# A change to a kernel

A Trainium2 kernel in raw Bass for eight cores. Each change is traced through the code before it is run; then its result is given, and at the end why.

## The inputs

From the reference program:

~~~python
kernel_name = 'mk_rec_standalone_d1_rec_r8_981db7'
_drawn_inputs = setup_inputs
def setup_inputs(seed: int=0):
    np.random.seed(seed)
    _w = jnp.asarray
    def _rec_inputs():
        import jax
        import jax.numpy as jnp
        _rk = jax.random.key(seed)
        r_query = -9.80646e-05 + 1.00041 * jax.random.normal(jax.random.fold_in(_rk, 1), (2048, 128), jnp.float32)
        r_keys = -9.97791e-05 + 0.999858 * jax.random.normal(jax.random.fold_in(_rk, 2), (2048, 200, 128), jnp.float32)
        r_mask = jax.random.randint(jax.random.fold_in(_rk, 3), (2048, 200), 0, 2, jnp.int32)
        return (r_query, r_keys, r_mask)
    r_query, r_keys, r_mask = _rec_inputs()
    def _L0_rec_setup():
        import jax, jax.numpy as jnp
        import numpy as np
        EMBED_DIM = 128
        HIDDEN_DIM = 64
        BATCH = 512
        SEQ_LEN = 200
        NEG_INF = -1000000000.0
        key = jax.random.key(seed)
        ks = jax.random.split(key, 9)
        d, h = (EMBED_DIM, HIDDEN_DIM)
        query = jax.random.normal(ks[0], (BATCH, d), dtype=jnp.float32)
        keys = jax.random.normal(ks[1], (BATCH, SEQ_LEN, d), dtype=jnp.float32)
        mask = jax.random.randint(ks[2], (BATCH, SEQ_LEN), 0, 2, dtype=jnp.int32)
        s1 = 1.0 / np.sqrt(4 * d)
        s2 = 1.0 / np.sqrt(h)
        W1 = jax.random.uniform(ks[3], (4 * d, h), jnp.float32, -s1, s1)
        b1 = jax.random.uniform(ks[4], (h,), jnp.float32, -s1, s1)
        W2 = jax.random.uniform(ks[5], (h, h), jnp.float32, -s2, s2)
        b2 = jax.random.uniform(ks[6], (h,), jnp.float32, -s2, s2)
        W3 = jax.random.uniform(ks[7], (h, 1), jnp.float32, -s2, s2)
        b3 = jax.random.uniform(ks[8], (1,), jnp.float32, -s2, s2)
        return {'query': query, 'keys': keys, 'mask': mask, 'W1': W1, 'b1': b1, 'W2': W2, 'b2': b2, 'W3': W3, 'b3': b3}
    _L0_rec_all = _L0_rec_setup()
    _L0_rec_in = {k: v for k, v in _L0_rec_all.items() if k in ('W1', 'b1', 'W2', 'b2', 'W3', 'b3')}
    del _L0_rec_all
    return {'r_query': r_query, 'r_keys': r_keys, 'r_mask': r_mask, 'L0_rec_W1': _L0_rec_in['W1'], 'L0_rec_b1': _L0_rec_in['b1'], 'L0_rec_W2': _L0_rec_in['W2'], 'L0_rec_b2': _L0_rec_in['b2'], 'L0_rec_W3': _L0_rec_in['W3'], 'L0_rec_b3': _L0_rec_in['b3']}
def setup_inputs(seed=0):
    import zlib
    import numpy as np
    out = dict(_drawn_inputs(seed))
    spreads = {}
    factors = {'L0_rec_b1': 8.0, 'L0_rec_b2': 2.989}
    for name, (base, spread) in spreads.items():
        noise = np.random.default_rng([zlib.crc32(name.encode()), seed]).standard_normal(out[name].shape)
        drawn = base * np.exp(spread * noise) if base else spread * noise
        out[name] = jnp.asarray(drawn.astype(out[name].dtype))
    for name, factor in factors.items():
        out[name] = (out[name] * factor).astype(out[name].dtype)
    return out
~~~

## The kernel

This version passes the check below.

~~~python
from contextlib import ExitStack
import numpy as np
import concourse.bass as bass
import concourse.mybir as mybir
from concourse.alu_op_type import AluOpType as ALU
F32 = mybir.dt.float32
BF16 = mybir.dt.bfloat16
I32 = mybir.dt.int32
ACT = mybir.ActivationFunctionType
AX = mybir.AxisListType
P = 128
NCORES = 8
TAKEN = 3e38
B, S, D, H = 2048 // NCORES, 200, 128, 64
CB = 16
NCH = B // CB
STEP = CB // 2
NSTEP = B // STEP
QT = 2 * S
RING = 6
LARGEST = 3.4e38
MASK_AFTER = 5
LOAD = 4
MASK_PARTS, MASK_BEFORE = (0, 3, 7, NCH), (None, 5, 8)
PIECES = [(0, 0, 4), (0, 4, 8), (0, 8, 12), (0, 12, 16), (1, 0, 8), (1, 8, 16)]
PARTS = 3
EXACT = NCH - 2
QUADS, R4 = 4, 4
QUAD_ORDER = (0, 2, 1, 3)
W1_AT, QT_AT, EARLY = 0, 4 * H, 4 * H + B
W2_AT = EARLY
W3_AT, B1_AT, B2_AT, B3_AT = (W2_AT + H + n for n in range(4))
SEL_AT = B3_AT + 1
NOT0_AT, IS2_AT = SEL_AT + R4, SEL_AT + R4 + 1
PARAMS = IS2_AT + 1
WE_ROWS = 128
WE_START = 96
WE_SINGLE = 16
BLOCK = 8
SLICES = (36, 42, 48, 54, 59, 64)
EXACT_AFTER = 8
BURST = 2
BANKS = 4
JUNK = 4
WARM = 7
OUT_PARTS = 2
SOFTMAX_OPS = [[[0], [], []], [[1], [], []], [[], [], []]]
LAST_OPS = [[[], [], [0]], [[], [1], []]]
def softmax_ops(n):
    return LAST_OPS if n == NCH - 1 else SOFTMAX_OPS
def l3_step(n):
    return min(2 * n + 3, NSTEP)
def broadcast_plan():
    units = [(n, u, q) for n in range(NCH) for u in range(2) for q in QUAD_ORDER]
    plan, place = [], 0
    while sum(map(len, plan)) < len(units):
        done = sum(map(len, plan))
        plan.append([k for k in range(done, min(done + BURST, len(units)))
                     if place >= 2 * l3_step(units[k][0]) + 4])
        place += 1
    return units, plan
UNITS, PLAN = broadcast_plan()
LAST_STEP = (len(PLAN) + 1) // 2
def units_at(t, place):
    return PLAN[2 * t + place] if 0 <= 2 * t + place < len(PLAN) else []
def row_of(k, j):
    _, u, q = UNITS[k]
    return STEP * (q // 2) + 4 * j + 2 * u + q % 2
HELPED = [113, 115, 117, 119, 121]
def summed_through(k):
    return 2 * (k + 1 - sum(x <= k for x in HELPED))
def bank_plan():
    plan, last = {}, {bank: None for bank in range(BANKS)}
    def take(use):
        bank = next(iter(last))
        plan[use] = bank, last.pop(bank)
        last[bank] = use
    for t in range(LAST_STEP):
        for n in range(NCH - 1):
            if t == l3_step(n):
                take(("scores", n))
        for k in units_at(t, 0):
            take(("unit", k))
        if t == NSTEP:
            last = {**{BANKS + x: None for x in range(4)}, **last}
            take(("scores", NCH - 1))
        for k in units_at(t, 1):
            take(("unit", k))
    return plan
BANK = bank_plan()
def build_program():
    nc = bass.Bass("TRN2", target_bir_lowering=False)
    keys = nc.dram_tensor("keys", (NCH, D, CB * S), F32, kind="ExternalInput").ap()
    params = nc.dram_tensor("params", (P, PARAMS), F32, kind="ExternalInput").ap()
    mask = nc.dram_tensor("mask", (QUADS * R4 * PARTS, NCH, S), I32, kind="ExternalInput").ap()
    out = nc.dram_tensor("out", (D, B), F32, kind="ExternalOutput").ap()
    with ExitStack() as ctx:
        def sb(name, shape, dt=F32):
            return ctx.enter_context(nc.sbuf_tensor(name, shape, dt))
        def ps(name):
            return ctx.enter_context(nc.psum_tensor(name, [P, 512], F32))
        def sem(name):
            return ctx.enter_context(nc.semaphore(name))
        ring = sb("ring", [P, RING, CB * S])
        we = sb("we", [P, B, H])
        par = sb("par", [P, PARAMS])
        mask_sb = sb("mask_sb", [P, NCH, S], I32)
        w_key = sb("w_key", [P, H])
        w_query = sb("w_query", [P, H])
        w3_sb = sb("w3_sb", [P, 2, 32])
        warm = sb("warm", [P, 512], BF16)
        sel = sb("sel", [P, 2, R4, H], BF16)
        sel_exact = sb("sel_exact", [P, 2, R4, H])
        taken = sb("taken", [P, 2])
        bias1 = sb("bias1", [P, B // 2])
        h1 = sb("h1", [P, 2, 2, QT])
        h2 = sb("h2", [P, 2, 2, 2, QT])
        lim = sb("lim", [P, 2, S], BF16)
        drop = sb("drop", [P, QUADS, 32], BF16)
        sc = sb("sc", [P, 2, S])
        pr = sb("pr", [P, 2, S])
        norm = sb("norm", [P, S])
        rinv = sb("rinv", [P, 2])
        nmax = sb("nmax", [P, 2])
        rsum = sb("rsum", [P, 2])
        high = sb("high", [P, S], BF16)
        rest = sb("rest", [P, S])
        middle = sb("middle", [P, S], BF16)
        parts = sb("parts", [P, 2, S], BF16)
        spare = [we[:, 8 * x:8 * x + 8, :].rearrange("p r h -> p (r h)")[:, 0:QT] for x in range(2 * len(HELPED))]
        help_prob, help_prod = spare[:len(HELPED)], spare[len(HELPED):]
        junk = sb("junk", [P, JUNK, S])
        out_t = sb("out_t", [P, B])
        w4 = par[:, W1_AT + 3 * H:W1_AT + 4 * H]
        q_t = par[:, QT_AT:QT_AT + B]
        w2 = par[:, W2_AT:W2_AT + H]
        ps_1 = [ps("ps_10"), ps("ps_11")]
        ps_2 = [ps("ps_20"), ps("ps_21")]
        ps_b = [ps(f"ps_b{i}") for i in range(BANKS)] + ps_2 + ps_1
        def l2_bank(t, half):
            return (ps_1 if t == NSTEP - 1 else ps_2)[half]
        early_loaded = sem("early_loaded")
        params_loaded = sem("params_loaded")
        mask_loaded = [sem(f"mask_loaded{i}") for i in range(len(MASK_BEFORE))]
        first_keys = [sem(f"first_keys{i}") for i in range(len(PIECES))]
        keys_loaded = [[sem(f"keys_loaded{i}_{x}") for x in range(CB // LOAD)] for i in range(RING)]
        w1_ready = sem("w1_ready")
        w1_copied = sem("w1_copied")
        qw_done = sem("qw_done")
        bias1_ready = sem("bias1_ready")
        cleared = sem("cleared")
        warm_ready = sem("warm_ready")
        mask_cleared = sem("mask_cleared")
        w3_ready = sem("w3_ready")
        sel_cleared = sem("sel_cleared")
        sel_ready = sem("sel_ready")
        taken_ready = sem("taken_ready")
        limits_ready = sem("limits_ready")
        we_rows = sem("we_rows")
        we_scaled = sem("we_scaled")
        we_slice = sem("we_slice")
        l1_done = sem("l1_done")
        relu1_done = sem("relu1_done")
        l2_done = sem("l2_done")
        relu2_done = sem("relu2_done")
        l3_done = sem("l3_done")
        drop_cleared = sem("drop_cleared")
        drop_ready = sem("drop_ready")
        max_ready = sem("max_ready")
        exp_done = sem("exp_done")
        rinv_ready = sem("rinv_ready")
        split = sem("split")
        parts_ready = sem("parts_ready")
        exact_cleared = sem("exact_cleared")
        sel_exact_ready = sem("sel_exact_ready")
        normalised = [sem(f"normalised{n}") for n in range(EXACT, NCH)]
        bc_done = sem("bc_done")
        rows_summed = sem("rows_summed")
        help_copied = sem("help_copied")
        help_product = sem("help_product")
        help_summed = sem("help_summed")
        stored = sem("stored")
        block = ctx.enter_context(nc.Block())
        @block.sync
        def _(sp):
            def load_mask(part):
                n0, n1 = MASK_PARTS[part:part + 2]
                for q in range(QUADS):
                    sp.dma_start(mask_sb[32 * q:32 * q + R4 * PARTS, n0:n1, :],
                                 mask[q * R4 * PARTS:(q + 1) * R4 * PARTS, n0:n1, :]).then_inc(mask_loaded[part], 16)
            sp.dma_start(par[:, 0:EARLY], params[:, 0:EARLY]).then_inc(early_loaded, 16)
            for i, (n, i0, i1) in enumerate(PIECES):
                sp.dma_start(ring[:, n, i0 * S:i1 * S], keys[n][:, i0 * S:i1 * S]).then_inc(first_keys[i], 16)
                if i == MASK_AFTER:
                    sp.wait_ge(mask_cleared, 1)
                    load_mask(0)
            for n in range(PIECES[-1][0] + 1, NCH):
                if n in MASK_BEFORE:
                    load_mask(MASK_BEFORE.index(n))
                for x in range(CB // LOAD):
                    if n >= RING:
                        sp.wait_ge(rows_summed, CB * (n - RING + 1) + LOAD * x)
                    part = slice(x * LOAD * S, (x + 1) * LOAD * S)
                    sp.dma_start(ring[:, n % RING, part], keys[n][:, part]).then_inc(keys_loaded[n % RING][x], 16)
            for part in range(OUT_PARTS):
                rows = slice(part * B // OUT_PARTS, (part + 1) * B // OUT_PARTS)
                sp.wait_ge(rows_summed, summed_through(rows.stop // 2 - 1))
                if rows.stop == B:
                    sp.wait_ge(help_summed, 2 * len(HELPED))
                sp.dma_start(out[:, rows], out_t[:, rows]).then_inc(stored, 16)
            sp.wait_ge(stored, 16 * OUT_PARTS)
        @block.gpsimd
        def _(pool):
            nc.gpsimd.memset(w3_sb[:, :, :], 0.0).then_inc(cleared, 1)
            nc.gpsimd.memset(sel[:, :, :, :], 0.0).then_inc(sel_cleared, 1)
            nc.gpsimd.memset(drop[:, :, :], 0.0).then_inc(drop_cleared, 1)
            nc.gpsimd.memset(mask_sb[:, :, :], 0).then_inc(mask_cleared, 1)
            pool.wait_ge(params_loaded, 16)
            nc.gpsimd.tensor_scalar(taken[:, 0:1], par[:, B3_AT:B3_AT + 1], TAKEN, 1.0, ALU.add, ALU.mult).then_inc(taken_ready, 1)
            nc.gpsimd.tensor_scalar(taken[:, 1:2], par[:, B3_AT:B3_AT + 1], TAKEN, -1.0, ALU.add, ALU.mult).then_inc(taken_ready, 1)
            def weights(h0, h1):
                for h in range(h0, h1):
                    ins = nc.gpsimd.tensor_scalar(we[:, WE_ROWS:, h], q_t[:, WE_ROWS:], w4[:, h:h + 1], w_key[:, h:h + 1],
                                                  ALU.mult, ALU.add)
                if h1 == H:
                    ins.then_inc(we_slice, 1)
            def split_parts(n):
                b = n % 2
                pool.wait_ge(rinv_ready, n + 1)
                if n >= 1:
                    pool.wait_ge(parts_ready, n)
                nc.gpsimd.tensor_scalar(norm[:, :], pr[:, b, :], rinv[:, b:b + 1], 1.0, ALU.mult, ALU.mult).then_inc(split, 1)
                nc.gpsimd.tensor_scalar(high[:, :], pr[:, b, :], rinv[:, b:b + 1], par[:, NOT0_AT:NOT0_AT + 1],
                                        ALU.mult, ALU.mult).then_inc(split, 1)
                pool.wait_ge(split, 4 * n + 2)
                nc.gpsimd.tensor_tensor(rest[:, :], norm[:, :], high[:, :], ALU.add).then_inc(split, 1)
                pool.wait_ge(split, 4 * n + 3)
                nc.gpsimd.tensor_scalar(middle[:, :], rest[:, :], par[:, IS2_AT:IS2_AT + 1], 1.0,
                                        ALU.mult, ALU.mult).then_inc(split, 1)
                pool.wait_ge(split, 4 * n + 4)
                if n >= 2:
                    pool.wait_ge(bc_done, 2 * QUADS * (n - 1))
                nc.gpsimd.tensor_tensor(parts[:, b, :], rest[:, :], middle[:, :], ALU.add).then_inc(parts_ready, 1)
            def normalise(n):
                pool.wait_ge(rinv_ready, n + 1)
                nc.gpsimd.tensor_scalar(norm[:, :], pr[:, n % 2, :], rinv[:, n % 2:n % 2 + 1], 1.0,
                                        ALU.mult, ALU.mult).then_inc(normalised[n - EXACT], 1)
            def products(k):
                x, n = HELPED.index(k), UNITS[k][0]
                pool.wait_ge(help_copied, x + 1)
                for j in range(2):
                    i = row_of(k, j)
                    nc.gpsimd.tensor_tensor(help_prod[x][:, j * S:(j + 1) * S],
                                            help_prob[x][:, j * S:(j + 1) * S],
                                            ring[:, n % RING, i * S:(i + 1) * S], ALU.mult).then_inc(help_product, 1)
            pool.wait_ge(w1_ready, 2)
            done = 0
            for n in range(NCH):
                upto = SLICES[n] if n < len(SLICES) else H
                if done < upto:
                    weights(done, upto)
                done = upto
                if n < EXACT:
                    split_parts(n)
                if n == EXACT_AFTER - 2:
                    nc.gpsimd.memset(sel_exact[:, :, :, :], 0.0).then_inc(exact_cleared, 1)
            normalise(EXACT)
            for k in HELPED:
                products(k)
        @block.scalar
        def _(act):
            act.dma_start(par[:, EARLY:], params[:, EARLY:]).then_inc(params_loaded, 16)
            act.wait_ge(params_loaded, 16)
            act.wait_ge(cleared, 1)
            for u in range(2):
                for j in range(2):
                    ins = nc.scalar.copy(w3_sb[j * H:(j + 1) * H, u, 2 * u + j:2 * u + j + R4 * (PARTS - 1) + 1:R4],
                                         par[j * H:(j + 1) * H, W3_AT:W3_AT + 1].to_broadcast([H, PARTS]))
            ins.then_inc(w3_ready, 1)
            act.wait_ge(qw_done, 1)
            nc.scalar.activation(bias1[:, :], ps_2[0][:, 0:B // 2], ACT.Identity,
                                 bias=par[:, B1_AT:B1_AT + 1]).then_inc(bias1_ready, 1)
            act.wait_ge(sel_cleared, 1)
            for q in range(QUADS):
                rows = slice(32 * q, 32 * (q + 1))
                ins = nc.scalar.copy(sel[rows, q % 2, :, :],
                                     par[rows, SEL_AT:SEL_AT + R4].unsqueeze(2).to_broadcast([32, R4, H]))
            ins.then_inc(sel_ready, 1)
            act.wait_ge(bias1_ready, 1)
            def relu1(t, j):
                k = 2 * t + j
                act.wait_ge(l1_done, k + 1)
                if t >= 2:
                    act.wait_ge(l2_done, 2 * (t - 1))
                for u in range(2):
                    ins = nc.scalar.activation(h1[:, t % 2, j, u * S:(u + 1) * S], ps_1[k % 2][:, u * S:(u + 1) * S],
                                               ACT.Relu, bias=bias1[:, 2 * k + u:2 * k + u + 1])
                ins.then_inc(relu1_done, 1)
            def relu2(t, half):
                n = t // 2
                act.wait_ge(l2_done, 2 * t + half + 1)
                if n >= 2:
                    act.wait_ge(l3_done, n - 1)
                nc.scalar.activation(h2[:, n % 2, t % 2, half, :], l2_bank(t, half)[:, 0:QT], ACT.Relu,
                                     bias=par[:, B2_AT:B2_AT + 1]).then_inc(relu2_done, 1)
            def exps(n):
                act.wait_ge(max_ready, n + 1)
                if n >= 2:
                    act.wait_ge(parts_ready, n - 1)
                nc.scalar.activation(pr[:, n % 2, 0:S], sc[:, n % 2, :], ACT.Exp, bias=nmax[:, n % 2:n % 2 + 1], scale=-1.0,
                                     accum_out=rsum[:, n % 2:n % 2 + 1]).then_inc(exp_done, 1)
            def drops():
                act.wait_ge(drop_cleared, 1)
                for q in range(QUADS):
                    rows = slice(32 * q, 32 * (q + 1))
                    ins = nc.scalar.mul(drop[rows, q, 0:R4 * PARTS].rearrange("p (x r) -> p x r", x=PARTS),
                                        par[rows, SEL_AT:SEL_AT + R4].unsqueeze(1).to_broadcast([32, PARTS, R4]),
                                        par[rows, IS2_AT:IS2_AT + 1])
                ins.then_inc(drop_ready, 1)
            def limits(n):
                if n == 0:
                    act.wait_ge(taken_ready, 2)
                if n in MASK_PARTS:
                    act.wait_ge(mask_loaded[MASK_PARTS.index(n)], 16 * QUADS)
                if n >= 2:
                    act.wait_ge(l3_done, n - 1)
                nc.scalar.activation(lim[:, n % 2, :], mask_sb[:, n, :], ACT.Relu, scale=taken[:, 1:2],
                                     bias=taken[:, 0:1]).then_inc(limits_ready, 1)
            def normalise(n):
                act.wait_ge(rinv_ready, n + 1)
                act.wait_ge(parts_ready, EXACT)
                nc.scalar.mul(rest[:, :], pr[:, n % 2, :], rinv[:, n % 2:n % 2 + 1]).then_inc(normalised[n - EXACT], 1)
            def help_copy(k):
                x = HELPED.index(k)
                act.wait_ge(bc_done, k + 1)
                nc.scalar.copy(help_prob[x], ps_b[BANK["unit", k][0]][:, 0:2 * S]).then_inc(help_copied, 1)
            def help_sum(k):
                x = HELPED.index(k)
                for j in range(2):
                    act.wait_ge(help_product, 2 * x + j + 1)
                    r = CB * UNITS[k][0] + row_of(k, j)
                    product = help_prod[x][:, j * S:(j + 1) * S]
                    nc.scalar.activation(product, product, ACT.Copy, accum_out=out_t[:, r:r + 1]).then_inc(help_summed, 1)
            for t in range(NSTEP):
                relu1(t, 0)
                if t == 0:
                    drops()
                relu1(t, 1)
                if t == l3_step(0) - 1:
                    limits(0)
                if t >= 1:
                    for n in range(NCH - 1):
                        if t == l3_step(n):
                            limits(n + 1)
                            exps(n)
                    relu2(t - 1, 0)
                    relu2(t - 1, 1)
            relu2(NSTEP - 1, 0)
            relu2(NSTEP - 1, 1)
            help_copy(113)
            exps(NCH - 1)
            normalise(NCH - 1)
            help_copy(115)
            help_sum(113)
            help_copy(117)
            help_sum(115)
            help_copy(119)
            help_sum(117)
            help_copy(121)
            help_sum(119)
            help_sum(121)
        @block.tensor
        def _(pe):
            pe.wait_ge(warm_ready, 1)
            for _ in range(WARM):
                pe.matmul(ps_b[0][:, :], warm[:, 0:P], warm[:, :], start=True, stop=True)
            pe.wait_ge(w1_ready, 2)
            for half in range(2):
                mm = pe.matmul(ps_2[0][half * H:(half + 1) * H, 0:B // 2], w_query[:, :], q_t[:, half:B:2],
                               start=True, stop=True)
            mm.then_inc(qw_done, 1)
            pe.wait_ge(params_loaded, 16)
            def layer1(t, j):
                k, n = 2 * t + j, t // 2
                i0 = 4 * k % CB
                if n <= PIECES[-1][0]:
                    for i, piece in enumerate(PIECES):
                        if piece[:2] == (n, i0):
                            pe.wait_ge(first_keys[i], 16)
                else:
                    pe.wait_ge(keys_loaded[n % RING][i0 // LOAD], 16 * (n // RING + (n % RING > PIECES[-1][0])))
                if 4 * k < WE_SINGLE:
                    pe.wait_ge(we_rows, k + 1)
                elif 4 * k < WE_ROWS and 4 * k % BLOCK == 0:
                    pe.wait_ge(we_rows, k + BLOCK // 4)
                elif 4 * k == WE_ROWS:
                    pe.wait_ge(we_slice, 1)
                if k >= 2:
                    pe.wait_ge(relu1_done, k - 1)
                for u in range(2):
                    for half in range(2):
                        r = 4 * k + 2 * u + half
                        i = r % CB
                        mm = pe.matmul(ps_1[k % 2][half * H:(half + 1) * H, u * S:(u + 1) * S], we[:, r, :],
                                       ring[:, n % RING, i * S:(i + 1) * S], start=True, stop=True)
                mm.then_inc(l1_done, 1)
            def layer2(t):
                pe.wait_ge(relu1_done, 2 * t + 2)
                for half in range(2):
                    if 1 <= t < NSTEP - 1:
                        pe.wait_ge(relu2_done, 2 * (t - 1) + half + 1)
                    for j in range(2):
                        mm = pe.matmul(l2_bank(t, half)[j * H:(j + 1) * H, 0:QT], w2[half * H:(half + 1) * H, :],
                                       h1[half * H:(half + 1) * H, t % 2, j, :], start=True, stop=True)
                    mm.then_inc(l2_done, 1)
            def free_bank(use, number):
                bank, former = BANK[use, number]
                if former and former[0] == "scores":
                    pe.wait_ge(max_ready, former[1] + 1)
                elif former and former[1] in HELPED:
                    pe.wait_ge(help_copied, HELPED.index(former[1]) + 1)
                elif former:
                    pe.wait_ge(rows_summed, summed_through(former[1]))
                elif bank == BANKS - 1:
                    pe.wait_ge(we_rows, WE_ROWS // 4)
                return ps_b[bank]
            def layer3(n):
                pe.wait_ge(relu2_done, 4 * (n + 1))
                if n == 0:
                    pe.wait_ge(w3_ready, 1)
                    pe.wait_ge(drop_ready, 1)
                pe.wait_ge(limits_ready, n + 1)
                bank = free_bank("scores", n)
                for q in range(QUADS):
                    pe.matmul(bank[32 * q:32 * (q + 1), 0:S], drop[:, q, :], lim[:, n % 2, :],
                              start=True, stop=False)
                for u in range(2):
                    for q in range(QUADS):
                        mm = pe.matmul(bank[32 * q:32 * (q + 1), 0:S], w3_sb[:, u, :],
                                       h2[:, n % 2, q // 2, q % 2, u * S:(u + 1) * S], start=False, stop=u == 1)
                mm.then_inc(l3_done, 1)
            def broadcast(units):
                for k in units:
                    if k == 0:
                        pe.wait_ge(sel_ready, 1)
                    n = UNITS[k][0]
                    if k % (2 * QUADS) == 0 and n < EXACT:
                        pe.wait_ge(parts_ready, n + 1)
                    elif k % (2 * QUADS) == 0:
                        pe.wait_ge(normalised[n - EXACT], 1)
                        pe.wait_ge(sel_exact_ready, QUADS)
                    formers = [BANK["unit", x][1] for x in units if x >= k]
                    if not (formers[0] and formers[-1] and formers[0][0] == formers[-1][0] == "unit" and len(formers) > 1
                            and HELPED[0] > formers[-1][1] > formers[0][1]):
                        free_bank("unit", k)
                for j in range(2):
                    for k in units:
                        n, u, q = UNITS[k]
                        pair = slice(64 * (q // 2), 64 * (q // 2 + 1))
                        one, probs = (sel, parts[pair, n % 2, :]) if n < EXACT else (sel_exact, (norm, rest)[n - EXACT][pair, :])
                        for half in range(2):
                            mm = pe.matmul(ps_b[BANK["unit", k][0]][half * H:(half + 1) * H, j * S:(j + 1) * S],
                                           one[pair, q % 2, 2 * u + j, :], probs, start=True, stop=True)
                        if j == 1:
                            mm.then_inc(bc_done, 1)
            for t in range(LAST_STEP):
                if t < NSTEP:
                    layer1(t, 0)
                    layer1(t, 1)
                for n in range(NCH - 1):
                    if t == l3_step(n):
                        layer3(n)
                if t == NSTEP - 1:
                    layer2(t - 1)
                    broadcast(units_at(t, 0))
                    layer2(t)
                    broadcast(units_at(t, 1))
                elif t == NSTEP:
                    broadcast(units_at(t, 0))
                    layer3(NCH - 1)
                    broadcast(units_at(t, 1))
                else:
                    broadcast(units_at(t, 0))
                    if 1 <= t < NSTEP:
                        layer2(t - 1)
                    broadcast(units_at(t, 1))
        @block.vector
        def _(dve):
            nc.vector.memset(warm[:, :], 0.0).then_inc(warm_ready, 1)
            dve.wait_ge(early_loaded, 16)
            w1 = [par[:, W1_AT + n * H:W1_AT + (n + 1) * H] for n in range(4)]
            w_key_ps = ps_b[BANKS - 1][:, 0:H]
            w4_ps = ps_b[BANKS - 1][:, H:2 * H]
            nc.vector.tensor_tensor(w_key_ps, w1[1], w1[2], ALU.subtract).then_inc(w1_copied, 1)
            nc.vector.tensor_copy(w4_ps, w4).then_inc(w1_copied, 1)
            nc.vector.tensor_tensor(w_query[:, :], w1[0], w1[2], ALU.add).then_inc(w1_ready, 1)
            nc.vector.tensor_tensor(w_key[:, :], w1[1], w1[2], ALU.subtract).then_inc(w1_ready, 1)
            dve.wait_ge(w1_copied, 2)
            def weights(k):
                for r in range(4 * k, 4 * k + 4):
                    ins = nc.vector.scalar_tensor_tensor(out=we[:, r, :], in0=w4, scalar=q_t[:, r:r + 1],
                                                         in1=w_key_ps,
                                                         op0=ALU.mult, op1=ALU.add)
                ins.then_inc(we_rows, 1)
            def block(r):
                return we[:, r:r + BLOCK, :]
            def scale(r):
                nc.vector.tensor_tensor(block(r), w4_ps.unsqueeze(1).to_broadcast([P, BLOCK, H]),
                                        q_t[:, r:r + BLOCK].unsqueeze(2).to_broadcast([P, BLOCK, H]),
                                        ALU.mult).then_inc(we_scaled, 1)
            def shift(r):
                dve.wait_ge(we_scaled, (r - WE_SINGLE) // BLOCK + 1)
                nc.vector.tensor_tensor(block(r), block(r), w_key_ps.unsqueeze(1).to_broadcast([P, BLOCK, H]),
                                        ALU.add).then_inc(we_rows, BLOCK // 4)
            def blocks(r0, r1):
                scale(r0)
                for r in range(r0, r1, BLOCK):
                    if r + BLOCK < r1:
                        scale(r + BLOCK)
                    shift(r)
            for k in range(WE_SINGLE // 4):
                weights(k)
            blocks(WE_SINGLE, WE_START)
            later = {6: (WE_START, WE_START + BLOCK), 7: (WE_START + BLOCK, WE_ROWS)}
            def exact_selection(q):
                if q == 0:
                    dve.wait_ge(exact_cleared, 1)
                rows = slice(32 * q, 32 * (q + 1))
                nc.vector.tensor_scalar(sel_exact[rows, q % 2, :, :],
                                        par[rows, SEL_AT:SEL_AT + R4].unsqueeze(2).to_broadcast([32, R4, H]),
                                        par[rows, IS2_AT:IS2_AT + 1], -1.0, ALU.mult, ALU.mult).then_inc(sel_exact_ready, 1)
            def softmax(n, op):
                b = n % 2
                if op == 0:
                    if EXACT_AFTER <= n < EXACT_AFTER + QUADS:
                        exact_selection(n - EXACT_AFTER)
                    dve.wait_ge(l3_done, n + 1)
                    if n >= 2:
                        dve.wait_ge(exp_done, n - 1)
                    nc.vector.tensor_scalar(sc[:, b, :], ps_b[BANK["scores", n][0]][:, 0:S], -1.0, LARGEST, ALU.mult, ALU.min,
                                            accum_out=nmax[:, b:b + 1]).then_inc(max_ready, 1)
                else:
                    dve.wait_ge(exp_done, n + 1)
                    nc.vector.reciprocal(rinv[:, b:b + 1], rsum[:, b:b + 1]).then_inc(rinv_ready, 1)
            def sum_rows(k):
                n = UNITS[k][0]
                bank = ps_b[BANK["unit", k][0]]
                dve.wait_ge(bc_done, k + 1)
                for j in range(2):
                    m = summed_through(k) - 2 + j
                    i = row_of(k, j)
                    if m >= JUNK:
                        dve.wait_ge(rows_summed, m - JUNK + 1)
                    nc.vector.scalar_tensor_tensor(
                        out=junk[:, m % JUNK, :], in0=ring[:, n % RING, i * S:(i + 1) * S],
                        scalar=1.0, in1=bank[:, j * S:(j + 1) * S], op0=ALU.mult, op1=ALU.mult,
                        accum_out=out_t[:, CB * n + i:CB * n + i + 1]).then_inc(rows_summed, 1)
            def softmax_at(place, x):
                for n in range(NCH):
                    since = place - 2 * l3_step(n)
                    for op in softmax_ops(n)[since][x] if 0 <= since < len(softmax_ops(n)) else []:
                        softmax(n, op)
            for t in range(LAST_STEP):
                for place in range(2):
                    ks = units_at(t, place)
                    for x in range(BURST + 1):
                        softmax_at(2 * t + place, x)
                        if x < len(ks) and ks[x] not in HELPED:
                            sum_rows(ks[x])
                    if 2 * t + place in later:
                        blocks(*later[2 * t + place])
    return nc
def kernel(r_query, r_keys, r_mask, L0_rec_W1, L0_rec_b1, L0_rec_W2, L0_rec_b2, L0_rec_W3, L0_rec_b3):
    from concourse.bass_utils import run_bass_kernel_spmd
    query, keys, mask = (np.asarray(a) for a in (r_query, r_keys, r_mask))
    w1, b1, w2, b2, w3, b3 = (np.asarray(a) for a in (L0_rec_W1, L0_rec_b1, L0_rec_W2, L0_rec_b2, L0_rec_W3, L0_rec_b3))
    place = np.arange(P) % 32
    sel = ((place[:, None] % R4 == np.arange(R4)) & (place[:, None] < R4 * PARTS)).astype(np.float32)
    not0 = np.where(place >= R4, -1.0, 0.0).astype(np.float32)[:, None]
    is2 = np.where(place >= 2 * R4, -1.0, 0.0).astype(np.float32)[:, None]
    w1_cols = w1.reshape(4, D, H).transpose(1, 0, 2).reshape(D, 4 * H)
    twice = [np.concatenate([a, a], axis=0) for a in (w2, w3.reshape(H, 1), b1.reshape(H, 1), b2.reshape(H, 1))]
    b3_col = np.repeat(b3.reshape(1, 1), P, axis=0)
    in_maps = []
    for core in range(NCORES):
        rows = slice(core * B, (core + 1) * B)
        keys_t = np.ascontiguousarray(keys[rows].reshape(NCH, CB, S, D).transpose(0, 3, 1, 2)).reshape(NCH, D, CB * S)
        params = np.concatenate([w1_cols, query[rows].T, *twice, b3_col, sel, not0, is2], axis=1)
        m = mask[rows].reshape(NCH, 2, 2, 2, 2, S).transpose(1, 4, 3, 2, 0, 5).reshape(QUADS, 1, R4, NCH, S)
        m = np.concatenate([m] * PARTS, axis=1).reshape(QUADS * PARTS * R4, NCH, S)
        in_maps.append({"keys": keys_t, "params": np.ascontiguousarray(params),
                        "mask": np.ascontiguousarray(m)})
    nc = build_program()
    res = run_bass_kernel_spmd(nc, in_maps, core_ids=list(range(NCORES)))
    return np.concatenate([res.results[core]["out"].T for core in range(NCORES)], axis=0)
~~~

## The check

Each version is built for the chip and then run in the instruction-level simulator with its race detector on. The run must end, and the outputs must be finite and agree with the reference within bounds. A version can fail by a data race, a semaphore race, a deadlock, NaN or inf, wrong values, a read of memory that it has not written, or a refusal by the build. The simulator fills memory that was never written with NaN and refuses most reads of bytes that still belong to an earlier tile.

## Change 1, to the kernel above

~~~diff
--- before.py
+++ after.py
@@ -44,48 +44,56 @@
 JUNK = 4
 WARM = 7
 OUT_PARTS = 2
-SOFTMAX_OPS = [[[0], [], []], [[1], [], []], [[], [], []]]
-LAST_OPS = [[[], [], [0]], [[], [1], []]]
+POOL_LIMITS = 8
+SOFTMAX_OPS = [[[0], [1], []]]
+LAST_OPS = {NCH - 2: [[[0], [], [1]]], NCH - 1: [[[0], [], [1]]]}
 def softmax_ops(n):
-    return LAST_OPS if n == NCH - 1 else SOFTMAX_OPS
-def l3_step(n):
-    return min(2 * n + 3, NSTEP)
+    return LAST_OPS.get(n, SOFTMAX_OPS)
+def l3_place(n):
+    return {NCH - 2: 61, NCH - 1: 65}.get(n, 4 * (n + 1) + 3)
+def first_place(n):
+    return 4 * (n + 2) + 2 if n < EXACT else 0
 def broadcast_plan():
     units = [(n, u, q) for n in range(NCH) for u in range(2) for q in QUAD_ORDER]
     plan, place = [], 0
     while sum(map(len, plan)) < len(units):
         done = sum(map(len, plan))
         plan.append([k for k in range(done, min(done + BURST, len(units)))
-                     if place >= 2 * l3_step(units[k][0]) + 4])
+                     if place >= first_place(units[k][0])])
         place += 1
     return units, plan
 UNITS, PLAN = broadcast_plan()
-LAST_STEP = (len(PLAN) + 1) // 2
-def units_at(t, place):
-    return PLAN[2 * t + place] if 0 <= 2 * t + place < len(PLAN) else []
+LAST_PLACE = len(PLAN)
+def units_at(place):
+    return PLAN[place] if place < len(PLAN) else []
 def row_of(k, j):
     _, u, q = UNITS[k]
     return STEP * (q // 2) + 4 * j + 2 * u + q % 2
-HELPED = [113, 115, 117, 119, 121]
+HELPED = [105, 108, 111, 114, 117, 120, 122]
 def summed_through(k):
     return 2 * (k + 1 - sum(x <= k for x in HELPED))
 def bank_plan():
-    plan, last = {}, {bank: None for bank in range(BANKS)}
-    def take(use):
+    plan, layers, units = {}, {BANKS + x: None for x in (2, 3, 1, 0)}, {bank: None for bank in range(BANKS)}
+    def take(last, use):
         bank = next(iter(last))
         plan[use] = bank, last.pop(bank)
         last[bank] = use
-    for t in range(LAST_STEP):
-        for n in range(NCH - 1):
-            if t == l3_step(n):
-                take(("scores", n))
-        for k in units_at(t, 0):
-            take(("unit", k))
-        if t == NSTEP:
-            last = {**{BANKS + x: None for x in range(4)}, **last}
-            take(("scores", NCH - 1))
-        for k in units_at(t, 1):
-            take(("unit", k))
+    for place in range(LAST_PLACE):
+        c, x = divmod(place, 4)
+        if x == 0 and c < NCH:
+            for k in range(4 * c, 4 * c + 4):
+                take(layers, ("layer1", k))
+        for n in range(NCH):
+            if place == l3_place(n):
+                take(layers, ("scores", n))
+        if place == 4 * NCH:
+            units = {**layers, **units}
+            layers = units
+        for k in units_at(place):
+            take(units, ("unit", k))
+        if x < 2 and c < NCH:
+            for half in range(2):
+                take(layers, ("layer2", 4 * c + 2 * x + half))
     return plan
 BANK = bank_plan()
 def build_program():
@@ -137,8 +145,8 @@
         ps_1 = [ps("ps_10"), ps("ps_11")]
         ps_2 = [ps("ps_20"), ps("ps_21")]
         ps_b = [ps(f"ps_b{i}") for i in range(BANKS)] + ps_2 + ps_1
-        def l2_bank(t, half):
-            return (ps_1 if t == NSTEP - 1 else ps_2)[half]
+        def bank_of(use, number):
+            return ps_b[BANK[use, number][0]]
         early_loaded = sem("early_loaded")
         params_loaded = sem("params_loaded")
         mask_loaded = [sem(f"mask_loaded{i}") for i in range(len(MASK_BEFORE))]
@@ -156,6 +164,7 @@
         sel_ready = sem("sel_ready")
         taken_ready = sem("taken_ready")
         limits_ready = sem("limits_ready")
+        pool_limits = sem("pool_limits")
         we_rows = sem("we_rows")
         we_scaled = sem("we_scaled")
         we_slice = sem("we_slice")
@@ -241,6 +250,12 @@
                 if n >= 2:
                     pool.wait_ge(bc_done, 2 * QUADS * (n - 1))
                 nc.gpsimd.tensor_tensor(parts[:, b, :], rest[:, :], middle[:, :], ALU.add).then_inc(parts_ready, 1)
+            def limits(n):
+                if n == POOL_LIMITS:
+                    pool.wait_ge(mask_loaded[-1], 16 * QUADS)
+                pool.wait_ge(l3_done, n - 1)
+                nc.gpsimd.tensor_scalar(lim[:, n % 2, :], mask_sb[:, n, :], 0, taken[:, 0:1],
+                                        ALU.is_equal, ALU.mult).then_inc(pool_limits, 1)
             def normalise(n):
                 pool.wait_ge(rinv_ready, n + 1)
                 nc.gpsimd.tensor_scalar(norm[:, :], pr[:, n % 2, :], rinv[:, n % 2:n % 2 + 1], 1.0,
@@ -262,10 +277,13 @@
                 done = upto
                 if n < EXACT:
                     split_parts(n)
+                if POOL_LIMITS <= n + 2 < NCH:
+                    limits(n + 2)
                 if n == EXACT_AFTER - 2:
                     nc.gpsimd.memset(sel_exact[:, :, :, :], 0.0).then_inc(exact_cleared, 1)
+            products(105)
             normalise(EXACT)
-            for k in HELPED:
+            for k in HELPED[1:]:
                 products(k)
         @block.scalar
         def _(act):
@@ -293,7 +311,7 @@
                 if t >= 2:
                     act.wait_ge(l2_done, 2 * (t - 1))
                 for u in range(2):
-                    ins = nc.scalar.activation(h1[:, t % 2, j, u * S:(u + 1) * S], ps_1[k % 2][:, u * S:(u + 1) * S],
+                    ins = nc.scalar.activation(h1[:, t % 2, j, u * S:(u + 1) * S], bank_of("layer1", k)[:, u * S:(u + 1) * S],
                                                ACT.Relu, bias=bias1[:, 2 * k + u:2 * k + u + 1])
                 ins.then_inc(relu1_done, 1)
             def relu2(t, half):
@@ -301,7 +319,7 @@
                 act.wait_ge(l2_done, 2 * t + half + 1)
                 if n >= 2:
                     act.wait_ge(l3_done, n - 1)
-                nc.scalar.activation(h2[:, n % 2, t % 2, half, :], l2_bank(t, half)[:, 0:QT], ACT.Relu,
+                nc.scalar.activation(h2[:, n % 2, t % 2, half, :], bank_of("layer2", 2 * t + half)[:, 0:QT], ACT.Relu,
                                      bias=par[:, B2_AT:B2_AT + 1]).then_inc(relu2_done, 1)
             def exps(n):
                 act.wait_ge(max_ready, n + 1)
@@ -341,34 +359,36 @@
                     r = CB * UNITS[k][0] + row_of(k, j)
                     product = help_prod[x][:, j * S:(j + 1) * S]
                     nc.scalar.activation(product, product, ACT.Copy, accum_out=out_t[:, r:r + 1]).then_inc(help_summed, 1)
-            for t in range(NSTEP):
-                relu1(t, 0)
-                if t == 0:
-                    drops()
-                relu1(t, 1)
-                if t == l3_step(0) - 1:
-                    limits(0)
-                if t >= 1:
-                    for n in range(NCH - 1):
-                        if t == l3_step(n):
-                            limits(n + 1)
-                            exps(n)
-                    relu2(t - 1, 0)
-                    relu2(t - 1, 1)
-            relu2(NSTEP - 1, 0)
-            relu2(NSTEP - 1, 1)
-            help_copy(113)
+            for c in range(NCH):
+                if c >= 2:
+                    exps(c - 2)
+                for g in range(4):
+                    relu1(2 * c + g // 2, g % 2)
+                    if c == g == 0:
+                        drops()
+                    if g == 1 and 1 <= c <= POOL_LIMITS:
+                        limits(c - 1)
+                for t in (2 * c, 2 * c + 1):
+                    for half in range(2):
+                        relu2(t, half)
+                    if t == 2 * NCH - 2:
+                        exps(NCH - 2)
+            help_copy(105)
+            help_sum(105)
+            help_copy(108)
             exps(NCH - 1)
             normalise(NCH - 1)
-            help_copy(115)
-            help_sum(113)
+            help_copy(111)
+            help_sum(108)
+            help_copy(114)
+            help_sum(111)
             help_copy(117)
-            help_sum(115)
-            help_copy(119)
+            help_sum(114)
+            help_copy(120)
             help_sum(117)
-            help_copy(121)
-            help_sum(119)
-            help_sum(121)
+            help_copy(122)
+            help_sum(120)
+            help_sum(122)
         @block.tensor
         def _(pe):
             pe.wait_ge(warm_ready, 1)
@@ -395,41 +415,48 @@
                     pe.wait_ge(we_rows, k + BLOCK // 4)
                 elif 4 * k == WE_ROWS:
                     pe.wait_ge(we_slice, 1)
-                if k >= 2:
-                    pe.wait_ge(relu1_done, k - 1)
+                bank = free_bank("layer1", k)
                 for u in range(2):
                     for half in range(2):
                         r = 4 * k + 2 * u + half
                         i = r % CB
-                        mm = pe.matmul(ps_1[k % 2][half * H:(half + 1) * H, u * S:(u + 1) * S], we[:, r, :],
+                        mm = pe.matmul(bank[half * H:(half + 1) * H, u * S:(u + 1) * S], we[:, r, :],
                                        ring[:, n % RING, i * S:(i + 1) * S], start=True, stop=True)
                 mm.then_inc(l1_done, 1)
             def layer2(t):
                 pe.wait_ge(relu1_done, 2 * t + 2)
                 for half in range(2):
-                    if 1 <= t < NSTEP - 1:
-                        pe.wait_ge(relu2_done, 2 * (t - 1) + half + 1)
+                    bank = free_bank("layer2", 2 * t + half)
                     for j in range(2):
-                        mm = pe.matmul(l2_bank(t, half)[j * H:(j + 1) * H, 0:QT], w2[half * H:(half + 1) * H, :],
+                        mm = pe.matmul(bank[j * H:(j + 1) * H, 0:QT], w2[half * H:(half + 1) * H, :],
                                        h1[half * H:(half + 1) * H, t % 2, j, :], start=True, stop=True)
                     mm.then_inc(l2_done, 1)
             def free_bank(use, number):
                 bank, former = BANK[use, number]
                 if former and former[0] == "scores":
                     pe.wait_ge(max_ready, former[1] + 1)
+                elif former and former[0] == "layer1":
+                    pe.wait_ge(relu1_done, former[1] + 1)
+                elif former and former[0] == "layer2":
+                    pe.wait_ge(relu2_done, former[1] + 1)
                 elif former and former[1] in HELPED:
                     pe.wait_ge(help_copied, HELPED.index(former[1]) + 1)
                 elif former:
                     pe.wait_ge(rows_summed, summed_through(former[1]))
                 elif bank == BANKS - 1:
                     pe.wait_ge(we_rows, WE_ROWS // 4)
+                elif bank == BANKS:
+                    pe.wait_ge(bias1_ready, 1)
                 return ps_b[bank]
             def layer3(n):
                 pe.wait_ge(relu2_done, 4 * (n + 1))
                 if n == 0:
                     pe.wait_ge(w3_ready, 1)
                     pe.wait_ge(drop_ready, 1)
-                pe.wait_ge(limits_ready, n + 1)
+                if n < POOL_LIMITS:
+                    pe.wait_ge(limits_ready, n + 1)
+                else:
+                    pe.wait_ge(pool_limits, n - POOL_LIMITS + 1)
                 bank = free_bank("scores", n)
                 for q in range(QUADS):
                     pe.matmul(bank[32 * q:32 * (q + 1), 0:S], drop[:, q, :], lim[:, n % 2, :],
@@ -463,27 +490,17 @@
                                            one[pair, q % 2, 2 * u + j, :], probs, start=True, stop=True)
                         if j == 1:
                             mm.then_inc(bc_done, 1)
-            for t in range(LAST_STEP):
-                if t < NSTEP:
-                    layer1(t, 0)
-                    layer1(t, 1)
-                for n in range(NCH - 1):
-                    if t == l3_step(n):
+            for place in range(LAST_PLACE):
+                c, x = divmod(place, 4)
+                if x == 0 and c < NCH:
+                    for g in range(4):
+                        layer1(2 * c + g // 2, g % 2)
+                for n in range(NCH):
+                    if place == l3_place(n):
                         layer3(n)
-                if t == NSTEP - 1:
-                    layer2(t - 1)
-                    broadcast(units_at(t, 0))
-                    layer2(t)
-                    broadcast(units_at(t, 1))
-                elif t == NSTEP:
-                    broadcast(units_at(t, 0))
-                    layer3(NCH - 1)
-                    broadcast(units_at(t, 1))
-                else:
-                    broadcast(units_at(t, 0))
-                    if 1 <= t < NSTEP:
-                        layer2(t - 1)
-                    broadcast(units_at(t, 1))
+                broadcast(units_at(place))
+                if x < 2 and c < NCH:
+                    layer2(2 * c + x)
         @block.vector
         def _(dve):
             nc.vector.memset(warm[:, :], 0.0).then_inc(warm_ready, 1)
@@ -521,7 +538,7 @@
             for k in range(WE_SINGLE // 4):
                 weights(k)
             blocks(WE_SINGLE, WE_START)
-            later = {6: (WE_START, WE_START + BLOCK), 7: (WE_START + BLOCK, WE_ROWS)}
+            later = {11: (WE_START, WE_START + BLOCK), 12: (WE_START + BLOCK, WE_ROWS)}
             def exact_selection(q):
                 if q == 0:
                     dve.wait_ge(exact_cleared, 1)
@@ -537,7 +554,7 @@
                     dve.wait_ge(l3_done, n + 1)
                     if n >= 2:
                         dve.wait_ge(exp_done, n - 1)
-                    nc.vector.tensor_scalar(sc[:, b, :], ps_b[BANK["scores", n][0]][:, 0:S], -1.0, LARGEST, ALU.mult, ALU.min,
+                    nc.vector.tensor_scalar(sc[:, b, :], bank_of("scores", n)[:, 0:S], -1.0, LARGEST, ALU.mult, ALU.min,
                                             accum_out=nmax[:, b:b + 1]).then_inc(max_ready, 1)
                 else:
                     dve.wait_ge(exp_done, n + 1)
@@ -557,18 +574,17 @@
                         accum_out=out_t[:, CB * n + i:CB * n + i + 1]).then_inc(rows_summed, 1)
             def softmax_at(place, x):
                 for n in range(NCH):
-                    since = place - 2 * l3_step(n)
+                    since = place - l3_place(n)
                     for op in softmax_ops(n)[since][x] if 0 <= since < len(softmax_ops(n)) else []:
                         softmax(n, op)
-            for t in range(LAST_STEP):
-                for place in range(2):
-                    ks = units_at(t, place)
-                    for x in range(BURST + 1):
-                        softmax_at(2 * t + place, x)
-                        if x < len(ks) and ks[x] not in HELPED:
-                            sum_rows(ks[x])
-                    if 2 * t + place in later:
-                        blocks(*later[2 * t + place])
+            for place in range(LAST_PLACE):
+                ks = units_at(place)
+                for x in range(BURST + 1):
+                    softmax_at(place, x)
+                    if x < len(ks) and ks[x] not in HELPED:
+                        sum_rows(ks[x])
+                if place in later:
+                    blocks(*later[place])
     return nc
 def kernel(r_query, r_keys, r_mask, L0_rec_W1, L0_rec_b1, L0_rec_W2, L0_rec_b2, L0_rec_W3, L0_rec_b3):
     from concourse.bass_utils import run_bass_kernel_spmd
~~~

### Trace

1. The hunks, in order.
- Constants: `POOL_LIMITS = 8`; new `SOFTMAX_OPS`, `LAST_OPS`, `l3_place`, `first_place`; places replace half-steps.
- `HELPED` grows to seven units from 105; `spare` then covers 14 slices of `we`.
- `bank_plan` keeps two dicts: layers (banks 6, 7, 5, 4) and units (banks 0 to 3), merged at place 64.
- `bank_of` replaces `l2_bank`; new semaphore `pool_limits`.
- Pool: `limits(n)` writes `lim`; `products(105)` moves ahead of `normalise`.
- ACT: chunk loop, `exps(c - 2)`, `limits(c - 1)`, a new tail.
- PE: `free_bank` guards layer 1, layer 2, scores and units; the loop runs over places.
- DVE: `later` moves from keys 6, 7 to 11, 12; the loop runs over places.

2. The plan by hand. `first_place(0) = 4 * (0 + 2) + 2 = 10`. Place 10 gets units 0, 1; place 11 gets 2, 3; place 12 gets 4, 5. Chunk n starts at place 4n+10 and has four places, so the plan is contiguous through chunk 13 (62 to 65). Chunks 14 and 15 follow at 66 to 73, and `LAST_PLACE` is 74. Scores: `l3_place(0)` = 7, `l3_place(1)` = 11, `l3_place(13)` = 59, then 61 and 65.

3. Bank order against PE order. At each place the plan takes layer1, scores, units, layer2; PE issues `layer1`, `layer3`, `broadcast`, `layer2`. The indices agree: k = 4c+g, and `2 * t + half` = 4c+2x+half. Layer1 k = 0 to 3 take banks 6, 7, 5, 4. Bank 4 held the query product read by ACT; `elif bank == BANKS: pe.wait_ge(bias1_ready, 1)` closes that.

4. Pool `limits`. Former value: Relu(mask·(−T) + T), that is T for mask 0 and 0 for mask 1. New value: `(mask == 0) * taken[:, 0:1]`, the same. All operands are in SBUF, as the Trainium skill's PSUM page requires of GpSimd. For n = 8, `l3_done >= 7` means `layer3(6)` has finished with `lim[0]`. `taken` and `mask_sb` reach Pool by ordered chains: `taken_ready` goes through ACT, `limits_ready` and PE to `l3_done`, and `mask_loaded[-1]` covers chunks 7 to 15. Calls cover n = 8 to 15, matching `n - POOL_LIMITS + 1`. This closes.

5. ACT order. `relu1` for t waits `l2_done` at 2(t−1), issued by PE in an earlier place. `limits(0)` is at c = 1 and `layer3(0)` at place 7. `exps(0)` is at c = 2, while DVE's op 1 for chunk 0 is at place 7: ACT reaches `exps(0)` after chunk 1's relu2, whose layer 2 is at places 4 and 5. No cycle is found there.

6. The first use of unit bank 3. The units dict starts as 0, 1, 2, 3, all with `None`, and `take` pops the first. Unit 0 takes bank 0, unit 1 bank 1, unit 2 bank 2, unit 3 bank 3. Scores no longer draw from this dict before the merge. So unit 3, at place 11, has `(3, None)`. In `free_bank`:
`elif bank == BANKS - 1: pe.wait_ge(we_rows, WE_ROWS // 4)`
BANKS − 1 = 3 and WE_ROWS // 4 = 32. The wait is there because DVE reads `w_key_ps` and `w4_ps` from this bank. Is 32 reached in time?

7. Counting `we_rows`. Only DVE increments it. `weights(k)` for k = 0 to 3 gives 4. `blocks(WE_SINGLE, WE_START)` covers rows 16 to 96, ten blocks at `BLOCK // 4` = 2, giving 20. The total before the place loop is 24. The rest comes from `later`:
`later = {11: (WE_START, WE_START + BLOCK), 12: (WE_START + BLOCK, WE_ROWS)}`
Key 11 adds one block (26), and key 12 adds three blocks (32). So 32 is reached only at the end of DVE's place 12.

8. What DVE does before that. At each place the body is:
`for x in range(BURST + 1): softmax_at(place, x)`, then `sum_rows(ks[x])`, and only afterwards `if place in later: blocks(*later[place])`.
At place 11, x = 0: op 0 for chunk 1 waits `l3_done >= 2`. PE issues `layer3(1)` at place 11 before the broadcast, so that can pass. Next is `sum_rows(2)`, with `dve.wait_ge(bc_done, 2 + 1)`. Units 0 and 1 have given `bc_done` = 2. Unit 2 must be broadcast before DVE can go on.

9. What PE does at place 11. It calls `broadcast([2, 3])`. The first loop does the waits for every unit in the burst. For both, `formers` is `[None, None]`, so the `if not (...)` condition is true and `free_bank` runs for each. Unit 2 on bank 2 has no wait. Unit 3 on bank 3 waits `we_rows >= 32`. The matmuls are in a second loop, `for j in range(2): for k in units:`, after all the waits. Unit 2's matmuls and its `mm.then_inc(bc_done, 1)` therefore stand behind unit 3's wait on PE's in-order stream.

10. Can anything break the cycle? PE waits for `we_rows` 32 and DVE stands at `bc_done` 3 with `we_rows` at 24. `bc_done` is incremented only in `broadcast`. Pool and ACT touch neither semaphore. Even if unit 2 were issued separately, `sum_rows(3)` would need unit 3, still before the first `later` block. With keys 6 and 7 all 32 counts came before the first unit's place; with keys 11 and 12 they do not. The cycle is independent of timing.

11. Could PE stop earlier? Layer 1 through c = 2 has k up to 11 and waits `we_rows` at most 10 at its block boundary, below 24. `broadcast([0, 1])` needs `parts_ready` 1: `split_parts(0)` needs `rinv_ready` 1, from DVE's place 7, x = 1, where there are no units. That passes, so both engines arrive at place 11.

12. Remaining places, briefly. The ring waits reach at most 16·10+12 = 172 rows, all before the first helped unit. Seven helped units use `we` rows 0 to 111, consumed by layer 1 by k = 27, long before chunk 13. In the tail, `help_copy(105)`, `help_sum(105)` and `products(105)` follow in a workable order. None of these is reached.

13. Weighing. The deadlock at place 11 is certain on every schedule and comes before any output is stored. No earlier race or illegal operand was found. The forecast is that the run stops, with PE waiting on `we_rows` for bank 3 and DVE waiting on `bc_done` for unit 2.

Verdict before the run: it deadlocks (chance of passing: 3 in 100).

### Result

The version deadlocked.

~~~text
DeadlockException: Deadlock detected!
simulate(): machine quiescent with 5 timeline(s) still parked — deadlock:
  Core 0: DVE waits for PE, PE waits for DVE.
  Core 0: DVE is stuck at I-2550 (EventSemaphore, just before kernel.py:571): bc_done (Sem167) is 2 and must be >= 3. PE I-1180 (Matmult, kernel.py:489) would add 1, but comes 6 instructions after I-1174, where PE is stuck; 125 more instructions would add to it.
  Core 0: PE is stuck at I-1174 (EventSemaphore, just before kernel.py:489): we_rows (Sem148) is 24 and must be >= 32. DVE I-2564 (TensorTensor, kernel.py:530) would add 2, but comes 14 instructions after I-2550, where DVE is stuck; 3 more instructions would add to it.
  Core 0: ACT is stuck at I-536 (EventSemaphore, just before kernel.py:314): l1_done (Sem151) is 12 and must be >= 13. PE I-1189 (Matmult, kernel.py:423) would add 1, but comes 15 instructions after I-1174, where PE is stuck; 51 more instructions would add to it.
  Core 0: PL is stuck at I-229 (EventSemaphore, just before kernel.py:241): rinv_ready (Sem160) is 1 and must be >= 2. DVE I-2556 (Reciprocal, kernel.py:561) would add 1, but comes 6 instructions after I-2550, where DVE is stuck; 14 more instructions would add to it.
  Core 0: SP is stuck at I-78 (EventSemaphore, just before kernel.py:213): rows_summed (Sem168) is 4 and must be >= 16. DVE I-2552 (TensorScalarPtr, kernel.py:571) would add 1, but comes 2 instructions after I-2550, where DVE is stuck; 237 more instructions would add to it.
~~~

## Trying a fix

Steps 6 to 10 found this fault: PE's wait for `we_rows` (24, needs 32) is bank 3's guard for unit 3, and DVE's wait for `bc_done` (2, needs 3) is `sum_rows(2)`, ahead of the `later` blocks at places 11 and 12. Those blocks must precede place 11.

~~~diff
--- before.py
+++ after.py
@@ -539,5 +539,5 @@
                 weights(k)
             blocks(WE_SINGLE, WE_START)
-            later = {11: (WE_START, WE_START + BLOCK), 12: (WE_START + BLOCK, WE_ROWS)}
+            later = {8: (WE_START, WE_START + BLOCK), 9: (WE_START + BLOCK, WE_ROWS)}
             def exact_selection(q):
                 if q == 0:
~~~

Places 8 and 9 hold no unit and no softmax, so DVE reaches both `later` calls after place 7 and raises `we_rows` from 24 to 32 before `sum_rows(0)` at place 10. The bank 3 guard stays whole, and the blocks wait only on DVE's own count. The merged banks and the tail from unit 105 were never run; recounted, their waits close. An unseen race or Pool's `is_equal` on int32 remains the risk. Chance of passing: 88 in 100.

The patched version passed the check.

The run confirms that no second fault was hidden behind the first in the simulator; the patched version was not run on a chip. The patch cures the fault: bank 3's guard is kept and now can be met. It gives up the later placement of the last four blocks, which now stand ahead of the first row sums. Keys 9 and 10 would also do by the code, since place 10 needs neither unit 2 nor unit 3; no run tested them.

## Why change 1 failed

The rule that decides is the code's own order: an engine's stream is in order, `broadcast` makes all waits of a burst before its first matmul, and `blocks` follows the `sum_rows` calls of its place. In the passing kernel the keys 6 and 7 put every block before the first units at place 10. A chip would hang too: the Trainium skill's hang page names unsatisfiable semaphore waits as a cause.

The trace in hindsight. Steps 6 to 10 decided it: bank 3's `None`, the count before the place loop, and the waits ahead of unit 2's matmuls.

Step 11 is false in "waits `we_rows` at most 10 at its block boundary": k = 10 gives 4k = 40, a multiple of 8, so the wait is 10 + 2 = 12. That is still below 24, and the message's `l1_done` of 12 shows those layers ran.

Step 12's "workable order" for the tail was asserted without tracing; the patched version's pass settles it for the simulator only. Its "None of these is reached" is false for the ring waits: the message has SP parked at the first of them, `rows_summed` 4 of 16.

Step 9 is false in "For both, `formers` is `[None, None]`": the list keeps only `x >= k`, so for unit 3 it is `[None]`; the condition is true all the same. Step 10 is loose in "touch neither semaphore": Pool and ACT have waits on `bc_done`, but increment neither semaphore, which is what the argument needs.

The trace named no second fault, and the patched version showed none.

To carry over. When work that fills a semaphore is moved later in one engine's loop, or a bank plan changes who first takes a guarded bank, count the semaphore at that first use and check that the filling engine is not itself waiting for the guarded instruction or one queued behind its wait.
